# Mamba phase: new step schedule for tensor-engine groups, separate eviction steps on ScalarE, and shifted steps for state saves, layernorm, residual and delta work

A Trainium2 kernel in raw Bass, reviewed for correctness before it was run.

## The reference

~~~python
import numpy as np
import jax
import jax.numpy as jnp
def _softmax(x, axis=-1):
    return jax.nn.softmax(x, axis=axis)
def _gelu(x):
    return jax.nn.gelu(x, approximate=True)
def _silu(x):
    return jax.nn.silu(x)
def _sigmoid(x):
    return jax.nn.sigmoid(x)
def _layernorm(x, axis=-1, eps=1e-05):
    m = jnp.mean(x, axis=axis, keepdims=True)
    v = jnp.var(x, axis=axis, keepdims=True)
    return (x - m) / jnp.sqrt(v + eps)
def _scatter_add(tgt, idx, src, axis=0):
    return tgt.at[idx].add(src)
def _segment_sum(src, seg, n):
    return jax.ops.segment_sum(src, seg, n)
kernel_name = 'mk_adaln_d1_jaxref_r4_be863a'
def setup_inputs(seed: int=0):
    np.random.seed(seed)
    _w = jnp.asarray
    def _L0_attn_setup():
        import jax, jax.numpy as jnp
        import numpy as np
        HIDDEN = 256
        D_INNER = 512
        DT_RANK = 64
        STATE = 16
        KCONV = 4
        def _selective_scan(u, delta, A, B, C):
            deltaA = jnp.exp(delta[..., None] * A)
            dBu = (delta * u)[..., None] * B[:, :, None, :]
            deltaA_t = jnp.moveaxis(deltaA, 1, 0)
            dBu_t = jnp.moveaxis(dBu, 1, 0)
            C_t = jnp.moveaxis(C, 1, 0)
            def step(h, inp):
                dA_i, dBu_i, C_i = inp
                h = dA_i * h + dBu_i
                y = jnp.einsum('bdn,bn->bd', h, C_i)
                return (h, y)
            h0 = jnp.zeros(u.shape[:1] + u.shape[2:] + (A.shape[1],), dtype=u.dtype)
            _, ys = jax.lax.scan(step, h0, (deltaA_t, dBu_t, C_t))
            return jnp.moveaxis(ys, 0, 1)
        key = jax.random.key(seed)
        ks = jax.random.split(key, 9)
        s = lambda k, shape, sc=0.02: jax.random.normal(k, shape, dtype=jnp.float32) * sc
        return {'x': jax.random.normal(ks[0], (2, 256, HIDDEN), dtype=jnp.float32), 'in_proj_w': s(ks[1], (2 * D_INNER, HIDDEN)), 'conv_w': s(ks[2], (D_INNER, 1, KCONV), 0.2), 'conv_b': s(ks[3], (D_INNER,), 0.1), 'x_proj_w': s(ks[4], (DT_RANK + 2 * STATE, D_INNER)), 'dt_proj_w': s(ks[5], (D_INNER, DT_RANK), 0.1), 'dt_proj_b': s(ks[6], (D_INNER,), 0.1), 'A_log': s(ks[7], (D_INNER, STATE), 0.5), 'out_proj_w': s(ks[8], (HIDDEN, D_INNER))}
    _L0_attn_in = _L0_attn_setup()
    def _L0_ffn_setup():
        import jax, jax.numpy as jnp
        from jax import lax
        import numpy as np
        D = 256
        N = 8
        K = 2
        KS = 1
        H = 2 * D
        B, S = (2, 256)
        def _moe(x_BSD, Wg_DN, Wl1_ND2H, Wl2_NHD):
            b, s, d = x_BSD.shape
            x_MD = x_BSD.reshape(b * s, d)
            Nr = N - KS
            s_raw_MN = x_MD @ Wg_DN
            routed = jax.nn.softmax(s_raw_MN[:, :Nr].astype(jnp.float32), axis=-1)
            shared = jax.nn.softmax(s_raw_MN[:, Nr:].astype(jnp.float32), axis=-1)
            _, idx_MK = lax.top_k(routed, K - KS)
            mask = jnp.sum(jax.nn.one_hot(idx_MK, Nr, dtype=jnp.float32), axis=1)
            sel = routed * mask
            routed_n = sel / jnp.sum(sel, axis=-1, keepdims=True)
            shared_n = shared / jnp.sum(shared, axis=-1, keepdims=True)
            gates_MN = jnp.concatenate([routed_n, shared_n], axis=-1).astype(x_MD.dtype)
            def step(y_MD, inp):
                w1_D2H, w2_HD, g_M = inp
                z = x_MD @ w1_D2H
                a, bgate = jnp.split(z, 2, axis=-1)
                h = jax.nn.silu(bgate) * a
                return (y_MD + g_M[:, None] * (h @ w2_HD), None)
            y0 = jnp.zeros_like(x_MD)
            y_MD, _ = lax.scan(step, y0, (Wl1_ND2H, Wl2_NHD, gates_MN.T))
            return y_MD.reshape(b, s, d)
        key = jax.random.key(seed)
        k1, k2, k3, k4 = jax.random.split(key, 4)
        scale = 1.0 / np.sqrt(D).astype(np.float32)
        x = jax.random.normal(k1, (B, S, D), dtype=jnp.float32)
        Wg = jax.random.normal(k2, (D, N), dtype=jnp.float32) * scale
        Wl1 = jax.random.normal(k3, (N, D, 2 * H), dtype=jnp.float32) * scale
        Wl2 = jax.random.normal(k4, (N, H, D), dtype=jnp.float32) * scale
        return {'x_BSD': x, 'Wg_DN': Wg, 'Wl1_ND2H': Wl1, 'Wl2_NHD': Wl2}
    _L0_ffn_in = _L0_ffn_setup()
    _L0_c = _w((lambda *s: np.random.randn(*s).astype(np.float32) * 0.05)(4, 256))
    _L0_wmod = _w((lambda *s: np.random.randn(*s).astype(np.float32) * 0.05)(256, 6 * 256) * 256 ** (-0.5))
    _d = {'L0_attn_x': _L0_attn_in['x'], 'L0_attn_in_proj_w': _L0_attn_in['in_proj_w'], 'L0_attn_conv_w': _L0_attn_in['conv_w'], 'L0_attn_conv_b': _L0_attn_in['conv_b'], 'L0_attn_x_proj_w': _L0_attn_in['x_proj_w'], 'L0_attn_dt_proj_w': _L0_attn_in['dt_proj_w'], 'L0_attn_dt_proj_b': _L0_attn_in['dt_proj_b'], 'L0_attn_A_log': _L0_attn_in['A_log'], 'L0_attn_out_proj_w': _L0_attn_in['out_proj_w'], 'L0_ffn_Wg_DN': _L0_ffn_in['Wg_DN'], 'L0_ffn_Wl1_ND2H': _L0_ffn_in['Wl1_ND2H'], 'L0_ffn_Wl2_NHD': _L0_ffn_in['Wl2_NHD'], 'L0_c': _L0_c, 'L0_wmod': _L0_wmod}
    _x0 = _d['L0_attn_x']
    _d['L0_attn_x'] = jax.random.normal(jax.random.fold_in(jax.random.key(seed), 1), (4, 2048, 256), dtype=_x0.dtype)
    del _x0
    return _d
def reference(L0_attn_x, L0_attn_in_proj_w, L0_attn_conv_w, L0_attn_conv_b, L0_attn_x_proj_w, L0_attn_dt_proj_w, L0_attn_dt_proj_b, L0_attn_A_log, L0_attn_out_proj_w, L0_ffn_Wg_DN, L0_ffn_Wl1_ND2H, L0_ffn_Wl2_NHD, L0_c, L0_wmod):
    def _L0_attn_ref(x, in_proj_w, conv_w, conv_b, x_proj_w, dt_proj_w, dt_proj_b, A_log, out_proj_w):
        import jax, jax.numpy as jnp
        import numpy as np
        HIDDEN = 256
        D_INNER = 512
        DT_RANK = 64
        STATE = 16
        KCONV = 4
        def _selective_scan(u, delta, A, B, C):
            deltaA = jnp.exp(delta[..., None] * A)
            dBu = (delta * u)[..., None] * B[:, :, None, :]
            deltaA_t = jnp.moveaxis(deltaA, 1, 0)
            dBu_t = jnp.moveaxis(dBu, 1, 0)
            C_t = jnp.moveaxis(C, 1, 0)
            def step(h, inp):
                dA_i, dBu_i, C_i = inp
                h = dA_i * h + dBu_i
                y = jnp.einsum('bdn,bn->bd', h, C_i)
                return (h, y)
            h0 = jnp.zeros(u.shape[:1] + u.shape[2:] + (A.shape[1],), dtype=u.dtype)
            _, ys = jax.lax.scan(step, h0, (deltaA_t, dBu_t, C_t))
            return jnp.moveaxis(ys, 0, 1)
        b, l, _ = x.shape
        xr = x @ in_proj_w.T
        xs, res = jnp.split(xr, 2, axis=-1)
        xc = jnp.moveaxis(xs, 1, 2)
        xc = jax.lax.conv_general_dilated(xc, conv_w, window_strides=(1,), padding=[(KCONV - 1, 0)], feature_group_count=D_INNER, dimension_numbers=('NCH', 'OIH', 'NCH'))
        xc = xc + conv_b[None, :, None]
        xs = jnp.moveaxis(xc, 2, 1)
        xs = jax.nn.silu(xs)
        x_dbl = xs @ x_proj_w.T
        dt, B, C = jnp.split(x_dbl, [DT_RANK, DT_RANK + STATE], axis=-1)
        delta = jax.nn.softplus(dt @ dt_proj_w.T + dt_proj_b)
        A = -jnp.exp(A_log.astype(jnp.float32))
        y = _selective_scan(xs, delta, A, B, C)
        y = y * jax.nn.silu(res)
        return y @ out_proj_w.T
    def _L0_ffn_ref(x_BSD, Wg_DN, Wl1_ND2H, Wl2_NHD):
        import jax, jax.numpy as jnp
        from jax import lax
        import numpy as np
        D = 256
        N = 8
        K = 2
        KS = 1
        H = 2 * D
        B, S = (2, 256)
        def _moe(x_BSD, Wg_DN, Wl1_ND2H, Wl2_NHD):
            b, s, d = x_BSD.shape
            x_MD = x_BSD.reshape(b * s, d)
            Nr = N - KS
            s_raw_MN = x_MD @ Wg_DN
            routed = jax.nn.softmax(s_raw_MN[:, :Nr].astype(jnp.float32), axis=-1)
            shared = jax.nn.softmax(s_raw_MN[:, Nr:].astype(jnp.float32), axis=-1)
            _, idx_MK = lax.top_k(routed, K - KS)
            mask = jnp.sum(jax.nn.one_hot(idx_MK, Nr, dtype=jnp.float32), axis=1)
            sel = routed * mask
            routed_n = sel / jnp.sum(sel, axis=-1, keepdims=True)
            shared_n = shared / jnp.sum(shared, axis=-1, keepdims=True)
            gates_MN = jnp.concatenate([routed_n, shared_n], axis=-1).astype(x_MD.dtype)
            def step(y_MD, inp):
                w1_D2H, w2_HD, g_M = inp
                z = x_MD @ w1_D2H
                a, bgate = jnp.split(z, 2, axis=-1)
                h = jax.nn.silu(bgate) * a
                return (y_MD + g_M[:, None] * (h @ w2_HD), None)
            y0 = jnp.zeros_like(x_MD)
            y_MD, _ = lax.scan(step, y0, (Wl1_ND2H, Wl2_NHD, gates_MN.T))
            return y_MD.reshape(b, s, d)
        return _moe(x_BSD, Wg_DN, Wl1_ND2H, Wl2_NHD)
    x = L0_attn_x
    mod = (_silu(L0_c) @ L0_wmod).reshape(L0_c.shape[0], 6, 1, -1)
    sa, ca, ga, sb, cb, gb = (mod[:, 0], mod[:, 1], mod[:, 2], mod[:, 3], mod[:, 4], mod[:, 5])
    ga = (2 * (ga >= 0) - 1) * jnp.maximum(jnp.abs(ga), 0.25)
    gb = (2 * (gb >= 0) - 1) * jnp.maximum(jnp.abs(gb), 0.25)
    h = _layernorm(x, axis=-1) * (1 + ca) + sa
    x = x + ga * _L0_attn_ref(h, L0_attn_in_proj_w, L0_attn_conv_w, L0_attn_conv_b, L0_attn_x_proj_w, L0_attn_dt_proj_w, L0_attn_dt_proj_b, L0_attn_A_log, L0_attn_out_proj_w)
    h = _layernorm(x, axis=-1) * (1 + cb) + sb
    x = x + gb * _L0_ffn_ref(h, L0_ffn_Wg_DN, L0_ffn_Wl1_ND2H, L0_ffn_Wl2_NHD)
    return x
_drawn_inputs = setup_inputs
def setup_inputs(seed=0):
    import zlib
    import numpy as np
    out = dict(_drawn_inputs(seed))
    spreads = {}
    factors = {}
    for name, (base, spread) in spreads.items():
        noise = np.random.default_rng([zlib.crc32(name.encode()), seed]).standard_normal(out[name].shape)
        drawn = base * np.exp(spread * noise) if base else spread * noise
        out[name] = jnp.asarray(drawn.astype(out[name].dtype))
    for name, factor in factors.items():
        out[name] = (out[name] * factor).astype(out[name].dtype)
    return out
~~~

## The kernel before

This version passed the check below.

Parts that the change does not touch are left out, as marked.

~~~python
from contextlib import ExitStack
import concourse.bass as bass
from concourse import mybir
F32 = mybir.dt.float32
I32 = mybir.dt.int32
ALU = mybir.AluOpType
ACT = mybir.ActivationFunctionType
AX_X = mybir.AxisListType.X
P = 128
BATCH, SEQ, D = 4, 2048, 256
DI, DT_RANK, STATE, KCONV = 512, 64, 16, 4
NEXP, H = 8, 512
NR = NEXP - 1
T = 512
NCHUNK = BATCH * SEQ // T
CPB = SEQ // T
TT = T // P
KD = D // P
KI = DI // P
DS = 32
NSET = DI // DS
NF = P // DS
NG = STATE // NF
SPC = P // DS
RING = 8
ABANK = 3
NBANK = 2
EPS = 1e-5
BIG = 3.4028234e38
NTILE = BATCH * SEQ // P
SLOT_TILES = NTILE + NR - 1
DT_ROWS = DT_RANK + 1
PROJ = DT_ROWS + 2 * STATE
SHARED_SETS = (6, 7, 10, 11, 14, 15)
OWN_SETS = tuple(s for s in range(NSET) if s not in SHARED_SETS)
EMPTY = 1 << 20
# ... lines 37 to 39 left out
def setup_program(nc, ins, t, mod2_dram, gb_dram, wout_dram):
    with ExitStack() as ctx:
        sem = lambda n: ctx.enter_context(nc.semaphore(n))
        sb = lambda n, s: ctx.enter_context(nc.sbuf_tensor(n, s, F32))
# ... lines 44 to 47 left out
        pc = ctx.enter_context(nc.psum_tensor("pc", [P, 2 * KD, BATCH], F32))
        pr = ctx.enter_context(nc.psum_tensor("pr", [P, 2, 2, D], F32))
# ... lines 50 to 126 left out
                nc.vector.tensor_scalar(pos[:], pos[:], 2.0, -1.0, ALU.mult, ALU.add).then_inc(rows_step, 1)
                dve.wait_ge(rows_step, step + 3)
                nc.vector.tensor_scalar(rows[:, 2:4, :], rows[:, 2:4, :], 0.25, None, ALU.max).then_inc(rows_step, 1)
                dve.wait_ge(rows_step, step + 4)
                nc.vector.tensor_tensor(ga[:, b, :], rows[:, 2, :], pos[:, 0, :], ALU.mult)
                nc.vector.tensor_tensor(mod2[:, 2, b, :], rows[:, 3, :], pos[:, 1, :], ALU.mult).then_inc(rows_step, 1)
                step += 5
                dve.wait_ge(rows_step, step)
                nc.vector.tensor_tensor(w_ga[:, b], w_raw[:], ga[:, b:b + 1, :].to_broadcast([P, KI, D]), ALU.mult).then_inc(scaled, 1)
        @block.tensor
        def _(pe):
            pe.wait_ge(c_loaded, 2 * 16)
            pe.wait_ge(c_silu, 1)
            for n in range(2 * KD):
                for kc in range(KD):
                    last = nc.tensor.matmul(pc[:, n, :], wmod[:, kc, n * P:(n + 1) * P], cs[:, kc, :],
                                            start=(kc == 0), stop=(kc == KD - 1))
            last.then_inc(cols_ready, 1)
            pe.wait_ge(c_spread, 1)
            for b in range(BATCH):
                if b:
                    pe.wait_ge(row_kept, b)
                for n, part in enumerate((2, 5, 3, 4)):
                    for kc in range(KD):
                        last = nc.tensor.matmul(pr[:, n // 2, n % 2, :], csb[:, b, kc, :], wmod[:, kc, part * D:(part + 1) * D],
                                                start=(kc == 0), stop=(kc == KD - 1))
                last.then_inc(row_ready, 1)
def mamba_program(nc, ins, t, bc_dram, x1_dram, wout_dram):
    x_in = ins["x"].rearrange("(c t p) d -> c p t d", t=TT, p=P)
    x1_out = x1_dram.rearrange("(c t p) d -> c p t d", t=TT, p=P)
    with ExitStack() as ctx:
        sem = lambda n: ctx.enter_context(nc.semaphore(n))
        sb = lambda n, s: ctx.enter_context(nc.sbuf_tensor(n, s, F32))
        ps = lambda n, s: ctx.enter_context(nc.psum_tensor(n, s, F32))
        xin = sb("xin", [P, TT, D])
        hT = xin[:].rearrange("p t d -> p (t d)").rearrange("p (k t) -> p k t", k=KD)
        stats, mv = sb("stats", [P, TT, 6]), sb("mv", [P, TT, 2])
        var, mean, rstd, shift = (sb(n, [P, TT]) for n in ("var", "mean", "rstd", "shift"))
        xpad, us, res = t["xpad"], sb("us", [P, 2, KI, T]), sb("res", [P, 2, KI, T])
        xdbl = sb("xdbl", [PROJ, T])
        delta, xres = sb("delta", [P, KI, T]), sb("xres", [P, TT, D])
        d_rep, u_rep = sb("d_rep", [P, 2, KI, T]), sb("u_rep", [P, 2, 2, T])
        b_rep, c_rep = sb("b_rep", [P, 2, NG * T]), sb("c_rep", [P, 2, NG * T])
        hs = sb("hs", [P, RING, NG, T])
        state = t["state"]
        banks = [ps(f"bank{i}", [P, T]) for i in range(NBANK)]
        y_ps, u_ps, dA = ps("y_ps", [P, T]), ps("u_ps", [P, 2, T]), ps("dA", [P, ABANK, T])
        x_loaded, stats_ready, rstd_step, shift_ready, xn_ready = sem("x_loaded"), sem("stats_ready"), sem("rstd_step"), sem("shift_ready"), sem("xn_ready")
        ln_step, hT_ready = sem("ln_step"), sem("hT_ready")
        turned, xs_made, res_made, conv_made = sem("turned"), sem("xs_made"), sem("res_made"), sem("conv_made")
        xdbl_made, dt_made, db_made, out_made = sem("xdbl_made"), sem("dt_made"), sem("db_made"), sem("out_made")
        halo_ready = sem("halo_ready")
        xs_ready, us_pre, us_ready, res_pre, res_ready = sem("xs_ready"), sem("us_pre"), sem("us_ready"), sem("res_pre"), sem("res_ready")
        xdbl_ready, bc_kept, bc_loaded = sem("xdbl_ready"), sem("bc_kept"), sem("bc_loaded")
        abs_ready, exp_ready, log_ready, delta_ready, du_ready = sem("abs_ready"), sem("exp_ready"), sem("log_ready"), sem("delta_ready"), sem("du_ready")
        drep_loaded, urep_loaded = [sem("drep_loaded0"), sem("drep_loaded1")], [sem("urep_loaded0"), sem("urep_loaded1")]
        da_ready, u_made = sem("da_ready"), sem("u_made")
        dbu_own, dbu_shared, scan_done, state_saved, hc_ready = sem("dbu_own"), sem("dbu_shared"), sem("scan_done"), sem("state_saved"), sem("hc_ready")
        y_ready, yg_ready = sem("y_ready"), sem("yg_ready")
        held, wout_loaded = sem("held"), sem("wout_loaded")
        xres_loaded, x1_ready, x1_stored = sem("xres_loaded"), sem("x1_ready"), sem("x1_stored")
        block = ctx.enter_context(nc.Block())
        N_OWN, N_SHARED = len(OWN_SETS), len(SHARED_SETS)
        plan = {0: [("T", 0), ("T", 1), ("XS", 0)], 1: [("XS", 1), ("XS", 2)], 2: [("XS", 3)], 3: [("CV", 0), ("CV", 1)],
                4: [("OP", 0), ("CV", 2)], 5: [("CV", 3), ("OP", 1)], 7: [("RS", 0), ("RS", 1)], 8: [("XP", 0), ("RS", 2)],
                9: [("RS", 3), ("DT", 0), ("DT", 1)], 10: [("DT", 2), ("DT", 3)], 12: [("DB", 0), ("DB", 1)], 13: [("DB", 2), ("DB", 3)]}
        order = [g for s in range(NSET) for g in plan.get(s, [])]
        front, back = [g for g in order if g[0] != "OP"], [g for g in order if g[0] == "OP"]
        bank_of = {g: i % NBANK for i, g in enumerate(order)}
        SUM_AT, SILU_AT, SILU_RES_AT, EXP_AT, LOG_AT, STATS_AT, RSTD_AT, DU_AT, NORM_AT = 2, 6, 9, 10, 11, 11, 10, 12, 15
        SHARED_AT = {1: (6, 7), 5: (10, 11), 9: (14, 15)}
        made = {"T": turned, "XS": xs_made, "RS": res_made, "CV": conv_made, "XP": xdbl_made, "DT": dt_made, "DB": db_made, "OP": out_made}
        kept = {"T": hT_ready, "XS": xs_ready, "RS": res_pre, "CV": us_pre, "XP": xdbl_ready, "DT": abs_ready, "DB": delta_ready, "OP": x1_ready}
        many = {"T": KD, "XS": KI, "RS": KI, "CV": KI, "XP": 1, "DT": KI, "DB": KI, "OP": 2}
        known = lambda c: isinstance(c, int)
        def count(g, c):
            chunk = 0 if c is None else c + 1 if g in front else c - 1
            return many[g[0]] * chunk + g[1] + 1
        def take_bank(pe, g, c):
            same = lambda x: bank_of[x] == bank_of[g]
            is_there = lambda x, b: x in front if known(b) and b == 0 else x in back if known(b) and b >= NCHUNK - 1 else True
            if c is None:
                before = [(x, None) for x in front[:front.index(g)] if same(x)]
            else:
                ahead = back[:back.index(g)] if known(c) and c == NCHUNK else order[:order.index(g)]
                before = [(x, c) for x in ahead if same(x) and is_there(x, c)]
                if not before:
                    earlier = c - 1 if not (known(c) and c == 0) else None
                    seq = front if earlier is None else order
                    before = [(x, earlier) for x in seq if same(x) and (earlier is None or is_there(x, earlier))]
            if before:
                x, b = before[-1]
                pe.wait_ge(kept[x[0]], count(x, b))
            return banks[bank_of[g]]
        def read_bank(eng, g, c):
            eng.wait_ge(made[g[0]], count(g, c))
            return banks[bank_of[g]]
        def bodies(eng, body):
            body(0, 0)
            body(1, 1)
            with eng.Fori(2, NCHUNK - 1 - CPB, CPB) as c:
                for i in range(CPB):
                    body(c + i if i else c, (2 + i) % CPB)
            body(NCHUNK - 2, 2)
            body(NCHUNK - 1, 3)
        has_back = lambda c: not (known(c) and c == 0)
        has_front = lambda c: not (known(c) and c == NCHUNK - 1)
        has_ahead = lambda c: not (known(c) and c >= NCHUNK - 2)
        @block.sync
        def _(sp):
            def load_x(f):
                sp.dma_start(xin[:], x_in[f]).then_inc(x_loaded, 16)
            def load_w_out(b):
                sp.dma_start(t["w_out"][:], wout_dram[b]).then_inc(wout_loaded, 16)
            def spread_bc(f, par):
                sp.wait_ge(xdbl_ready, f + 1)
                sp.dma_start(bc_dram, xdbl[DT_ROWS:PROJ, :]).then_inc(bc_kept, 16)
                hold(sp, bc_kept, 16 * f + 16, held)
                if not known(f) or f >= 2:
                    sp.wait_ge(dbu_own, N_OWN * (f - 1))
                    sp.wait_ge(dbu_shared, N_SHARED * (f - 1))
                    sp.wait_ge(hc_ready, NSET * (f - 1))
                for n, rep in enumerate((b_rep, c_rep)):
                    for nf in range(NF):
                        r = n * STATE + nf * NG
                        sp.dma_start(rep[DS * nf:DS * nf + DS, par, :],
                                     bc_dram[r:r + NG, :].rearrange("n t -> (n t)").partition_broadcast(DS)).then_inc(bc_loaded, 16)
            def spread_delta(c, q):
                hold(sp, delta_ready, KI * (c + 1), held)
                if not (known(c) and c == 0 and q < 2):
                    hold(sp, da_ready, NG * (NSET * c + KI * (q - 1)), held)
                for nf in range(NF):
                    sp.dma_start(d_rep[DS * nf:DS * nf + DS, q % 2], delta[DS * q:DS * q + DS, :, :]).then_inc(drep_loaded[q % 2], 16)
            def spread_u(c, q, par):
                hold(sp, du_ready, c + 1, held)
                if q == 3:
                    hold(sp, dbu_shared, N_SHARED * c + 2, held)
                elif not (known(c) and c == 0):
                    hold(sp, dbu_shared, N_SHARED * c - (2 if q == 2 else 0), held)
                for nf in range(NF):
                    sp.dma_start(u_rep[DS * nf:DS * nf + DS, q % 2], us[DS * q:DS * q + DS, par, 2:4, :]).then_inc(urep_loaded[q % 2], 16)
            def body(c, m):
                par = m % 2
                spread_delta(c, 1)
                spread_u(c, 1, par)
                if has_back(c):
                    if not (known(c) and c == 1):
                        hold(sp, x1_stored, 16 * (c - 1), held)
                    sp.dma_start(xres[:], x_in[c - 1]).then_inc(xres_loaded, 16)
                spread_u(c, 2, par)
                spread_delta(c, 2)
                if has_back(c):
                    if m == 0:
                        hold(sp, out_made, 2 * c, held)
# ... lines 281 to 285 left out
                if has_ahead(c):
                    hold(sp, res_made, KI * (c + 2), held)
                    load_x(c + 2)
                if has_front(c):
                    spread_bc(c + 1, 1 - par)
                    spread_delta(c + 1, 0)
# ... lines 292 to 304 left out
        def _(pe):
            def group(g, c, f, par=0):
                kind, j = g
                ps_ = take_bank(pe, g, c)
                if kind == "T":
                    if j == 0:
                        pe.wait_ge(xn_ready, f + 1)
                    for tt in range(TT):
                        last = nc.tensor.transpose(ps_[:, tt * P:(tt + 1) * P], xin[:, tt, j * P:(j + 1) * P], t["ident"][:])
                elif kind in ("XS", "RS"):
                    col = j * P + (DI if kind == "RS" else 0)
                    pe.wait_ge(hT_ready, KD * f + KD)
                    for k in range(KD):
                        last = nc.tensor.matmul(ps_[:, :], t["w_in"][:, k, col:col + P], hT[:, k, :], start=(k == 0), stop=(k == KD - 1))
                elif kind == "CV":
                    pe.wait_ge(xs_ready, KI * f + j + 1)
                    for k in range(KCONV):
                        last = nc.tensor.matmul(ps_[:, :], t["w_conv"][:, j, k, :], xpad[:, j, k:k + T], start=(k == 0), stop=(k == KCONV - 1))
                elif kind == "XP":
                    pe.wait_ge(us_ready, f + 1)
                    for k in range(KI):
                        last = nc.tensor.matmul(ps_[0:PROJ, :], t["w_x"][:, k, :], us[:, 1 - par, k, :], start=(k == 0), stop=(k == KI - 1))
                elif kind in ("DT", "DB"):
                    pe.wait_ge(xdbl_ready, f + 1)
                    last = nc.tensor.matmul(ps_[:, :], t["w_dt"][:, j * P:(j + 1) * P], xdbl[0:DT_ROWS, :], start=True, stop=True)
                elif kind == "OP":
                    pe.wait_ge(yg_ready, KI * c)
                    if j == 0:
# ... lines 333 to 348 left out
            def sum_states(c, j):
                pe.wait_ge(hc_ready, NSET * c + SPC * (j + 1))
                if not (known(c) and c == 0 and j == 0):
                    pe.wait_ge(yg_ready, KI * c + j)
                for g in range(NG):
                    for q in range(SPC):
                        last = nc.tensor.matmul(y_ps[DS * q:DS * q + DS, :], t["gather"][:], hs[:, (SPC * j + q) % RING, g, :],
                                                start=(g == 0), stop=(g == NG - 1), skip_group_check=True,
                                                tile_position=(0, DS * q))
                last.then_inc(y_ready, 1)
            def body(c, m):
                par = m % 2
                for s in range(NSET):
                    if s + 2 in OWN_SETS:
                        spread_u(c, s + 2, par)
                    for g in plan.get(s, []):
                        if has_front(c) if g in front else has_back(c):
                            group(g, c, c + 1, par)
                    if s == SUM_AT and has_back(c):
                        sum_states(c - 1, KI - 1)
                    if s > SPC and s % SPC == SUM_AT:
                        sum_states(c, s // SPC - 1)
                    if s + 2 >= NSET and has_front(c):
                        spread_u(c + 1, s + 2 - NSET, 1 - par)
            for g in front:
                group(g, None, 0, 1)
# ... lines 375 to 381 left out
        def _(act):
            def halo(f, m):
                act.wait_ge(conv_made, KI * f)
                nc.scalar.activation(xpad[:, :, 0:KCONV - 1], t["none"][:] if m == 0 else xpad[:, :, T:T + KCONV - 1], ACT.Copy).then_inc(halo_ready, 1)
                act.wait_ge(halo_ready, f)
            def group(g, c, f, m, first=False):
                kind, j = g
                if kind in ("OP", "DB"):
                    return
                half, b = m % 2, f // CPB
                second = known(f) and f == 1
                if kind == "XS" and j == 0 and not first:
                    halo(f, m)
                ps_ = read_bank(act, g, c)
                if kind == "T":
                    if j == 0:
                        act.wait_ge(turned, KD * (f + 1))
                    nc.scalar.activation(hT[:, j, :], ps_[:, :], ACT.Identity, scale=t["ca"][:, j, bass.ds(b, 1)],
                                         bias=t["sa"][:, j, bass.ds(b, 1)]).then_inc(hT_ready, 1)
                elif kind == "XS":
                    nc.scalar.activation(xpad[:, j, KCONV - 1:], ps_[:, :], ACT.Copy).then_inc(xs_ready, 1)
                elif kind == "RS":
                    if j == 0 and not first and not second:
                        act.wait_ge(out_made, 2 * (f - 1))
                    nc.scalar.activation(res[:, half, j, :], ps_[:, :], ACT.Copy).then_inc(res_pre, 1)
                elif kind == "CV":
                    if j == 0 and not first and not second:
                        act.wait_ge(u_made, N_OWN * (f - 1))
                        act.wait_ge(urep_loaded[0], 16 * NF * (f - 1))
                        act.wait_ge(urep_loaded[1], 16 * NF * 2 * (f - 1))
                    nc.scalar.activation(us[:, half, j, :], ps_[:, :], ACT.Identity, bias=t["cb"][:, j:j + 1]).then_inc(us_pre, 1)
                elif kind == "XP":
                    if not first:
                        act.wait_ge(db_made, KI * f)
                        act.wait_ge(bc_kept, 16 * f)
                    nc.scalar.activation(xdbl[:, :], ps_[0:PROJ, :], ACT.Identity, bias=t["row_one"][0:PROJ, :]).then_inc(xdbl_ready, 1)
                elif kind == "DT":
                    if j == 0 and not first:
                        for i in range(2):
                            act.wait_ge(drep_loaded[i], 16 * NF * 2 * f)
                        act.wait_ge(du_ready, f)
                    nc.scalar.activation(delta[:, j, :], ps_[:, :], ACT.Abs).then_inc(abs_ready, 1)
            def exp_delta(f):
                act.wait_ge(abs_ready, KI * f + KI)
                nc.scalar.activation(delta[:], delta[:], ACT.Exp, scale=-1.0).then_inc(exp_ready, 1)
            def logs(f):
                act.wait_ge(exp_ready, f + 1)
                nc.scalar.activation(delta[:], delta[:], ACT.Ln, bias=1.0).then_inc(log_ready, 1)
            def silu_u(f, half):
                act.wait_ge(us_pre, KI * f + KI)
                nc.scalar.activation(us[:, half], us[:, half], ACT.Silu).then_inc(us_ready, 1)
            def silu_res(f, half):
                act.wait_ge(res_pre, KI * f + KI)
                nc.scalar.activation(res[:, half], res[:, half], ACT.Silu).then_inc(res_ready, 1)
            def normalize(f):
                act.wait_ge(shift_ready, f + 1)
                for tt in range(TT):
                    last = nc.scalar.activation(xin[:, tt, :], xin[:, tt, :], ACT.Identity, scale=rstd[:, tt:tt + 1], bias=shift[:, tt:tt + 1])
                last.then_inc(xn_ready, 1)
            def exps(c, s):
                q, j = divmod(s, KI)
                if j == 0:
                    act.wait_ge(drep_loaded[q % 2], 16 * NF * (2 * c + q // 2 + 1))
                for g in range(NG):
                    u = NG * s + g
                    if u >= ABANK:
                        act.wait_ge(scan_done, NG * NSET * c + u - ABANK + 1)
                    elif not (known(c) and c == 0):
                        last = max(v for v in range(NG * NSET) if v % ABANK == u)
                        act.wait_ge(scan_done, NG * NSET * (c - 1) + last + 1)
                    nc.scalar.activation(dA[:, u % ABANK, :], d_rep[:, q % 2, j, :], ACT.Exp, scale=t["a"][:, u:u + 1]).then_inc(da_ready, 1)
            def save(c, s):
                act.wait_ge(scan_done, NG * (NSET * c + s + 1))
                nc.scalar.activation(state[:, NG * s:NG * s + NG], hs[:, s % RING, :, T - 1], ACT.Copy).then_inc(state_saved, 1)
            def body(c, m):
                for s in range(NSET):
                    exps(c, s)
                    if s:
                        save(c, s - 1)
                    elif has_back(c):
                        save(c - 1, NSET - 1)
                    if has_front(c):
                        for g in plan.get(s, []):
                            group(g, c, c + 1, (m + 1) % CPB)
                        if s == SILU_AT:
                            silu_u(c + 1, (m + 1) % 2)
                        if s == SILU_RES_AT:
                            silu_res(c + 1, (m + 1) % 2)
                        if s == EXP_AT:
                            exp_delta(c + 1)
                        if s == LOG_AT:
                            logs(c + 1)
                    if s == NORM_AT and has_ahead(c):
                        normalize(c + 2)
            normalize(0)
            for g in front:
                if g == ("XP", 0):
                    silu_u(0, 0)
                group(g, None, 0, 0, first=True)
            exp_delta(0)
            logs(0)
            silu_res(0, 0)
            normalize(1)
            bodies(act, body)
            save(NCHUNK - 1, NSET - 1)
        @block.vector
        def _(dve):
            def layernorm(f):
                dve.wait_ge(x_loaded, 16 * f + 16)
                for tt in range(TT):
                    last = nc.vector.bn_stats(stats[:, tt, :], xin[:, tt, :])
                last.then_inc(ln_step, 1)
                hold(dve, ln_step, f + 1, held)
                if not (known(f) and f == 0):
                    hold(dve, xn_ready, f, held)
                for tt in range(TT):
                    last = nc.vector.bn_aggr(mv[:, tt, :], stats[:, tt, :])
                last.then_inc(stats_ready, 1)
            def add_delta(f, j, c):
                ps_ = read_bank(dve, ("DB", j), c)
                if j == 0:
                    dve.wait_ge(log_ready, f + 1)
                nc.vector.scalar_tensor_tensor(out=delta[:, j, :], in0=ps_[:, :], scalar=0.0, in1=delta[:, j, :],
                                               op0=ALU.max, op1=ALU.add).then_inc(delta_ready, 1)
            def states_in(c, s, par):
                i = OWN_SETS.index(s)
                dve.wait_ge(u_made, N_OWN * c + i + 1)
                if s % KI == 0 and not (known(c) and c == 0 and s < RING):
                    dve.wait_ge(y_ready, SPC * c + (s - RING) // KI + 1)
                if s == 0:
                    dve.wait_ge(bc_loaded, 16 * 2 * NF * (c + 1))
                nc.vector.tensor_tensor(hs[:, s % RING], u_ps[:, i % 2, :].unsqueeze(1).to_broadcast([P, NG, T]),
                                        b_rep[:, par, :].rearrange("p (g t) -> p g t", g=NG), ALU.mult).then_inc(dbu_own, 1)
            def scan_set(c, s, m):
                if s in OWN_SETS:
                    dve.wait_ge(dbu_own, N_OWN * c + OWN_SETS.index(s) + 1)
                else:
                    dve.wait_ge(dbu_shared, N_SHARED * c + SHARED_SETS.index(s) + 1)
                if m:
                    dve.wait_ge(state_saved, NSET * (c - 1) + s + 1)
                for g in range(NG):
                    u = NG * s + g
                    dve.wait_ge(da_ready, NG * NSET * c + u + 1)
                    nc.vector.tensor_tensor_scan(hs[:, s % RING, g, :], dA[:, u % ABANK, :], hs[:, s % RING, g, :], state[:, u:u + 1] if m else 0.0,
                                                 ALU.mult, ALU.add).then_inc(scan_done, 1)
            def gate_y(c, j, half):
                dve.wait_ge(y_ready, KI * c + j + 1)
                if j == 0:
                    dve.wait_ge(res_ready, c + 1)
                nc.vector.tensor_tensor(res[:, half, j, :], y_ps[:], res[:, half, j, :], ALU.mult).then_inc(yg_ready, 1)
            def residual(c, j):
                ps_ = read_bank(dve, ("OP", j), c)
                if j == 0:
                    dve.wait_ge(xres_loaded, 16 * c)
                nc.vector.tensor_tensor(xres[:, 2 * j:2 * j + 2, :], ps_[:].rearrange("p (h d) -> p h d", h=2), xres[:, 2 * j:2 * j + 2, :],
                                        ALU.add).then_inc(x1_ready, 1)
            def body(c, m):
                par = m % 2
                states_in(c, 0, par)
                for s in range(NSET):
                    if s + 1 in OWN_SETS and (s + 1) % KI:
                        states_in(c, s + 1, par)
                    scan_set(c, s, m)
                    if s + 1 in OWN_SETS and (s + 1) % KI == 0:
                        states_in(c, s + 1, par)
                    if has_ahead(c) and s == STATS_AT:
                        layernorm(c + 2)
                    if has_back(c) and s == 3:
                        gate_y(c - 1, SPC - 1, 1 - par)
                    if has_back(c) and s in (5, 6):
                        residual(c, s - 5)
                    if s > SPC and s % SPC == 3:
                        gate_y(c, s // SPC - 1, par)
                    if has_front(c) and s in (12, 13):
                        add_delta(c + 1, 2 * (s - 12), c)
                        add_delta(c + 1, 2 * (s - 12) + 1, c)
            layernorm(0)
            for j in range(KI):
                add_delta(0, j, None)
            layernorm(1)
            bodies(dve, body)
            gate_y(NCHUNK - 1, KI - 1, 1)
            residual(NCHUNK, 0)
            residual(NCHUNK, 1)
        @block.gpsimd
        def _(pool):
            def rsqrt(f):
                hold(pool, stats_ready, f + 1, held)
                nc.gpsimd.tensor_scalar(var[:], mv[:, :, 1], EPS, None, ALU.add).then_inc(rstd_step, 1)
                nc.gpsimd.tensor_scalar(mean[:], mv[:, :, 0], -1.0, None, ALU.mult).then_inc(rstd_step, 1)
                hold(pool, rstd_step, 3 * f + 2, held)
                nc.gpsimd.tensor_tensor(rstd[:], var[:], t["mhalf"][:, 0:TT], ALU.pow).then_inc(rstd_step, 1)
                hold(pool, rstd_step, 3 * f + 3, held)
                nc.gpsimd.tensor_tensor(shift[:], mean[:], rstd[:], ALU.mult).then_inc(shift_ready, 1)
            def weigh_u(f, half):
                hold(pool, delta_ready, KI * (f + 1), held)
                pool.wait_ge(us_ready, f + 1)
                pool.wait_ge(xdbl_made, f + 1)
                nc.gpsimd.tensor_tensor(us[:, half], delta[:], us[:, half], ALU.mult).then_inc(du_ready, 1)
            def states_in(c, s, par):
                i = SHARED_SETS.index(s)
                q, j = divmod(s, KI)
                hold(pool, urep_loaded[q % 2], 16 * NF * (c + 1 if q == 2 else 2 * c + (q + 1) // 2), held)
                if not (known(c) and c == 0 and s < RING):
                    pool.wait_ge(y_ready, SPC * c + q - 1)
                nc.gpsimd.tensor_tensor(hs[:, s % RING], u_rep[:, q % 2, j - 2, :].unsqueeze(1).to_broadcast([P, NG, T]),
                                        b_rep[:, par, :].rearrange("p (g t) -> p g t", g=NG), ALU.mult).then_inc(dbu_shared, 1)
            def weigh_states(c, s, par):
                hold(pool, state_saved, NSET * c + s + 1, held)
                if s == 0:
                    pool.wait_ge(bc_loaded, 16 * 2 * NF * (c + 1))
                nc.gpsimd.tensor_tensor(hs[:, s % RING, :, :], hs[:, s % RING, :, :],
                                        c_rep[:, par, :].rearrange("p (g t) -> p g t", g=NG), ALU.mult).then_inc(hc_ready, 1)
            def body(c, m):
                par = m % 2
                for s in range(NSET):
                    weigh_states(c, s, par)
                    for n in SHARED_AT.get(s, ()):
                        states_in(c, n, par)
                    if s == RSTD_AT and has_ahead(c):
                        rsqrt(c + 2)
                    if s == DU_AT and has_front(c):
                        weigh_u(c + 1, 1 - par)
            rsqrt(0)
            weigh_u(0, 0)
            rsqrt(1)
            bodies(pool, body)
def shared_program(nc, ins, t, mod2_dram, x1_dram, rows_dram, slots_dram):
    x1_in = x1_dram.rearrange("(c t p) d -> c p t d", t=TT, p=P)
    rows_out = rows_dram.rearrange("(c t p) (w d) -> w c p t d", t=TT, p=P, w=2)
    with ExitStack() as ctx:
        sem = lambda n: ctx.enter_context(nc.semaphore(n))
        sb = lambda n, s, dt=F32: ctx.enter_context(nc.sbuf_tensor(n, s, dt))
        ps = lambda n, s: ctx.enter_context(nc.psum_tensor(n, s, F32))
        mod2, wg = sb("mod2_sb", [P, 3, BATCH, D]), sb("wg_sb", [P, KD, NEXP])
        w1s, w2s = sb("w1s", [P, KD, 2 * H]), sb("w2s", [P, KI, D])
        x1, h2, h2T = sb("x1_sb", [P, 2, TT, D]), sb("h2", [P, 2, TT, D]), sb("h2T", [P, 2, KD, T])
        stats, mv, var, rstd = sb("stats2", [P, TT, 6]), sb("mv2", [P, TT, 2]), sb("var2", [P, TT]), sb("rstd2", [P, TT])
        gs = sb("gs", [P, 6, TT])
# ... lines 621 to 814 left out
def routing_program(nc, t, slots_dram):
    NE = NTILE * NR
    with ExitStack() as ctx:
        sem = lambda n: ctx.enter_context(nc.semaphore(n))
        sb = lambda n, s, dt=F32: ctx.enter_context(nc.sbuf_tensor(n, s, dt))
# ... lines 820 to 827 left out
        prefix, total = (ctx.enter_context(nc.psum_tensor(n, [P, NTILE, NR], F32)) for n in ("prefix", "total"))
# ... lines 829 to 919 left out
def experts_program(nc, t, rows_dram, gb_dram, out):
    NB, AHEAD = 6, 4
    with ExitStack() as ctx:
        sem = lambda n: ctx.enter_context(nc.semaphore(n))
        sb = lambda n, s, dt=F32: ctx.enter_context(nc.sbuf_tensor(n, s, dt))
        ps = lambda n, s: ctx.enter_context(nc.psum_tensor(n, s, F32))
# ... lines 926 to 936 left out
        N = SLOT_TILES
# ... lines 938 to 1067 left out
def build(nc, ins, out):
    dram = lambda n, s: nc.dram_tensor(n, s, F32, kind="Internal").ap()
    mod2_dram = dram("mod2_rows", [P, 3, BATCH, D])
    gb_dram, rows_dram = dram("gb_rows", [BATCH, D]), dram("token_rows", [BATCH * SEQ, 2 * D])
    slots_dram = nc.dram_tensor("slots_list", [P * SLOT_TILES, 2], I32, kind="Internal").ap()
    bc_dram, x1_dram = dram("bc_rows", [2 * STATE, T]), dram("x1", [BATCH * SEQ, D])
    wout_dram = dram("w_out_rows", [BATCH, P, KI, D])
    with ExitStack() as ctx:
        sb = lambda n, s: ctx.enter_context(nc.sbuf_tensor(n, s, F32))
        keep = {"ident": sb("ident", [P, P]), "mhalf": sb("mhalf", [P, 8])}
        with ExitStack() as inner:
            sb = lambda n, s: inner.enter_context(nc.sbuf_tensor(n, s, F32))
            t = keep | {
                "gather": sb("gather", [P, DS]), "spread": sb("spread", [P, NF, DS]), "state": sb("state", [P, NSET * NG]), "xpad": sb("xpad", [P, KI, T + KCONV - 1]),
                "a": sb("a", [P, NSET * NG]), "cw": sb("cw", [P, KI, KCONV]), "cb": sb("cb", [P, KI]), "row_one": sb("row_one", [P, 1]),
                "w_in": sb("w_in", [P, KD, 2 * DI]), "w_x": sb("w_x", [P, KI, PROJ]), "w_dt": sb("w_dt", [DT_ROWS, DI]),
                "w_out": sb("w_out", [P, KI, D]), "w_conv": sb("w_conv", [P, KI, KCONV, P]), "sa": sb("sa", [P, KD, BATCH]),
# ... lines 1085 to 1087 left out
        with ExitStack() as inner:
            sb = lambda n, s, dt=F32: inner.enter_context(nc.sbuf_tensor(n, s, dt))
# ... lines 1090 to 1094 left out
def laid_out(x):
# ... lines 1096 to 1099 left out
    return {
# ... lines 1101 to 1104 left out
        "w_dt": c(np.concatenate([a["L0_attn_dt_proj_w"].T, a["L0_attn_dt_proj_b"][None]])),
        "a_cols": c(a["L0_attn_A_log"].reshape(KI, SPC, DS, NF, NG).transpose(3, 2, 1, 0, 4).reshape(P, NSET * NG)),
        "w_out": c(by_group(a["L0_attn_out_proj_w"].T)), "wg": c(a["L0_ffn_Wg_DN"]), "w1": c(a["L0_ffn_Wl1_ND2H"]), "w2": c(a["L0_ffn_Wl2_NHD"]),
        "c": c(a["L0_c"].reshape(BATCH, KD, P).transpose(2, 1, 0)), "wmod": c(a["L0_wmod"]),
    }
def kernel(**inputs):
# ... lines 1111 to 1114 left out
    ins = {k[3:]: nc.dram_tensor(k, v.shape, mybir.dt.from_np(v.dtype), kind="ExternalInput").ap() for k, v in arrays.items()}
    out = nc.dram_tensor("out", [BATCH * SEQ, D], F32, kind="ExternalOutput").ap()
# ... lines 1117 to 1120 left out
~~~

## The change

The change re-times the software pipeline of the Mamba phase, in which the front half of chunk c+1 and the back half of chunk c-1 run between the 16 scan steps of chunk c. TensorE groups get a new `plan`. ScalarE drains their banks from a separate `evict` table, usually one step later, so that it waits less on matmuls just issued. The residual projection brackets the first `RS` group, and the remaining `RS` groups fill later steps. The state save moves in front of the last exponential of each set, and the SiLU, Ln, statistics and delta steps move to suit.

~~~diff
--- before.py
+++ after.py
@@ -186,15 +186,19 @@
         held, wout_loaded = sem("held"), sem("wout_loaded")
         xres_loaded, x1_ready, x1_stored = sem("xres_loaded"), sem("x1_ready"), sem("x1_stored")
         block = ctx.enter_context(nc.Block())
         N_OWN, N_SHARED = len(OWN_SETS), len(SHARED_SETS)
-        plan = {0: [("T", 0), ("T", 1), ("XS", 0)], 1: [("XS", 1), ("XS", 2)], 2: [("XS", 3)], 3: [("CV", 0), ("CV", 1)],
-                4: [("OP", 0), ("CV", 2)], 5: [("CV", 3), ("OP", 1)], 7: [("RS", 0), ("RS", 1)], 8: [("XP", 0), ("RS", 2)],
-                9: [("RS", 3), ("DT", 0), ("DT", 1)], 10: [("DT", 2), ("DT", 3)], 12: [("DB", 0), ("DB", 1)], 13: [("DB", 2), ("DB", 3)]}
+        plan = {0: [("T", 0), ("T", 1)], 1: [("XS", 0), ("XS", 1)], 2: [("XS", 2), ("XS", 3)], 3: [("CV", 0)], 4: [("CV", 1), ("CV", 2)],
+                5: [("CV", 3), ("OP", 0)], 6: [("RS", 0), ("OP", 1)], 7: [("XP", 0)], 8: [("DT", 0), ("DT", 1)], 9: [("DT", 2), ("DT", 3)],
+                10: [("RS", 1)], 11: [("DB", 0), ("DB", 1)], 12: [("DB", 2), ("DB", 3)], 13: [("RS", 2), ("RS", 3)]}
+        evict = {1: [("T", 0), ("T", 1)], 2: [("XS", 0), ("XS", 1)], 3: [("XS", 2), ("XS", 3)], 4: [("CV", 0)], 5: [("CV", 1), ("CV", 2)],
+                 6: [("CV", 3)], 7: [("RS", 0)], 8: [("XP", 0)], 9: [("DT", 0), ("DT", 1)], 10: [("DT", 2), ("DT", 3)], 11: [("RS", 1)],
+                 14: [("RS", 2), ("RS", 3)]}
+        RESIDUAL_AT, DELTA_AT = {6: (0,), 7: (1,)}, {11: (0, 1), 12: (2, 3)}
         order = [g for s in range(NSET) for g in plan.get(s, [])]
         front, back = [g for g in order if g[0] != "OP"], [g for g in order if g[0] == "OP"]
         bank_of = {g: i % NBANK for i, g in enumerate(order)}
-        SUM_AT, SILU_AT, SILU_RES_AT, EXP_AT, LOG_AT, STATS_AT, RSTD_AT, DU_AT, NORM_AT = 2, 6, 9, 10, 11, 11, 10, 12, 15
+        SUM_AT, SILU_AT, SILU_RES_AT, EXP_AT, LOG_AT, STATS_AT, RSTD_AT, DU_AT, NORM_AT = 2, 7, 15, 10, 10, 12, 12, 12, 15
         SHARED_AT = {1: (6, 7), 5: (10, 11), 9: (14, 15)}
         made = {"T": turned, "XS": xs_made, "RS": res_made, "CV": conv_made, "XP": xdbl_made, "DT": dt_made, "DB": db_made, "OP": out_made}
         kept = {"T": hT_ready, "XS": xs_ready, "RS": res_pre, "CV": us_pre, "XP": xdbl_ready, "DT": abs_ready, "DB": delta_ready, "OP": x1_ready}
         many = {"T": KD, "XS": KI, "RS": KI, "CV": KI, "XP": 1, "DT": KI, "DB": KI, "OP": 2}
@@ -443,8 +447,13 @@
                 if j == 0:
                     act.wait_ge(drep_loaded[q % 2], 16 * NF * (2 * c + q // 2 + 1))
                 for g in range(NG):
                     u = NG * s + g
+                    if g == NG - 1:
+                        if s:
+                            save(c, s - 1)
+                        elif has_back(c):
+                            save(c - 1, NSET - 1)
                     if u >= ABANK:
                         act.wait_ge(scan_done, NG * NSET * c + u - ABANK + 1)
                     elif not (known(c) and c == 0):
                         last = max(v for v in range(NG * NSET) if v % ABANK == u)
@@ -455,14 +464,10 @@
                 nc.scalar.activation(state[:, NG * s:NG * s + NG], hs[:, s % RING, :, T - 1], ACT.Copy).then_inc(state_saved, 1)
             def body(c, m):
                 for s in range(NSET):
                     exps(c, s)
-                    if s:
-                        save(c, s - 1)
-                    elif has_back(c):
-                        save(c - 1, NSET - 1)
                     if has_front(c):
-                        for g in plan.get(s, []):
+                        for g in evict.get(s, []):
                             group(g, c, c + 1, (m + 1) % CPB)
                         if s == SILU_AT:
                             silu_u(c + 1, (m + 1) % 2)
                         if s == SILU_RES_AT:
@@ -547,15 +552,16 @@
                     if has_ahead(c) and s == STATS_AT:
                         layernorm(c + 2)
                     if has_back(c) and s == 3:
                         gate_y(c - 1, SPC - 1, 1 - par)
-                    if has_back(c) and s in (5, 6):
-                        residual(c, s - 5)
+                    if has_back(c):
+                        for j in RESIDUAL_AT.get(s, ()):
+                            residual(c, j)
                     if s > SPC and s % SPC == 3:
                         gate_y(c, s // SPC - 1, par)
-                    if has_front(c) and s in (12, 13):
-                        add_delta(c + 1, 2 * (s - 12), c)
-                        add_delta(c + 1, 2 * (s - 12) + 1, c)
+                    if has_front(c):
+                        for j in DELTA_AT.get(s, ()):
+                            add_delta(c + 1, j, c)
             layernorm(0)
             for j in range(KI):
                 add_delta(0, j, None)
             layernorm(1)
~~~

## The check

The check is the build for the chip, then a run in the instruction-level simulator with its race detector on. The run must end, and the outputs must be finite and agree with the reference within bounds. The ways it can end:

A. it passes
B. a data race: two accesses to the same memory (SBUF, PSUM or DRAM) that nothing orders, a PSUM bank conflict among them
C. a semaphore race: a wait that different increments can meet, or an increment or clear that is not ordered with a wait and can change what the wait sees
D. deadlock or hang: instructions wait on each other for ever, whether the build finds the cycle, the simulator stops, or the run times out
E. NaN or inf turns up in an output or on the way
F. wrong values: finite, but they differ from the reference by more than the check allows
G. a read of memory that was never written or still holds another tile's data, or an access out of bounds
H. the build refuses the kernel: no space, an operand or instruction that the hardware rules do not allow, or a check of the builder such as low-precision accumulation
I. the chip stops the program with an error

## The review, before the run

**Banks under the new order.** `order` has 25 groups and `bank_of` is the index mod 2. The tail is XP0 (13, bank 1), DT0–DT3 (14–17), RS1 (18, bank 0), DB0 (19, bank 1), DB1 (20, bank 0), DB2 (21, bank 1), DB3 (22, bank 0), RS2 (23, bank 1), RS3 (24, bank 0). The old tail was RS2, RS3, DT0–DT3, DB0–DB3. In the new one, two `RS` groups follow the `DB` groups.

**Prologue, the place that deserves the least trust.** TensorE runs `for g in front: group(g, None, 0, 1)`. ScalarE walks the same `front`, and only after the loop runs `exp_delta(0)` and `logs(0)`. The change left both untouched.

- TensorE up to DB1: DB0 needs DT3 kept (`abs_ready` 4) and DB1 needs RS1 kept (`res_pre` 2). Both arrive.
- TensorE at DB2: `take_bank` finds DB0 as the last user of bank 1 and waits for `delta_ready` ≥ 1.
- VectorE: `add_delta(0, 0, None)` passes `db_made` ≥ 1, then stops at `dve.wait_ge(log_ready, f + 1)`, which is 1.
- ScalarE: it evicts through RS1, returns at once for DB0–DB3, then reaches RS2. `read_bank` waits for `res_made` ≥ 3, but TensorE has made only RS0 and RS1, so the value is 2.
- `log_ready` is incremented only in `logs`, which ScalarE reaches after RS2 and RS3.

The cycle is: TensorE DB2 waits for VectorE, VectorE waits for ScalarE's `logs(0)`, ScalarE waits for TensorE's RS2, and RS2 stands behind DB2. The Trainium skill's "Trainium Architecture — The Big Picture" says each engine has its own instruction stream and engines synchronise only through semaphores, so nothing breaks the cycle. In the old order ScalarE's last prologue wait for a TensorE group was DT3, which needs no `DB` bank.

**Chunk body, a second cycle.** In `body(0, 0)`, VectorE at s = 12 calls `layernorm(c + 2)` before `add_delta(c + 1, 2, c)`.

- `layernorm(2)` waits for `x_loaded` ≥ 48.
- SyncE issues `load_x(2)` only after `hold(sp, res_made, KI * (c + 2), held)`, that is 8.
- The eighth increment is RS3 at TensorE step 13. RS2 stands before it and waits for DB2's bank, `delta_ready` ≥ 4 + 3 = 7.
- That is the `add_delta` behind the blocked `layernorm`.

Previously all `RS` groups were issued by step 9, before the `DB` groups. Repairing the prologue alone would therefore not be enough.

**Checked and found safe.**
- State save: before exponential g = 3, `save(c, s - 1)` needs `scan_done` NG·(NSET·c + s). Those scans need only exponentials already issued. `save` is a closure defined before `body` runs.
- Steps 5–7: RS0 needs CV3 kept and ScalarE does that at step 6. OP1 needs OP0 kept, by `residual` at VectorE step 6. ScalarE's RS0 wait `out_made` ≥ 2c needs OP1, which does not wait for RS0's bank.
- `silu_u` at step 7 precedes the XP0 eviction at step 8, and XP0 waits for `us_ready`.
- The step-10 evictions precede `exp_delta` and `logs` at step 10. DB0 starts at TensorE step 11.
- `evict` lists every front group except `DB` once, in the relative order of `plan`, so the cumulative counts match.
- Bank reuse still goes through `kept` and `made`, so no new unordered bank access appears.
- Shapes, operands, allocations and arithmetic are unchanged, so there is no new space, NaN or bounds risk.

The program stops before the first scan step, so any numerical effect comes too late to matter.

Chances: A 2%, B 1%, C 1%, D 94%, E 0%, F 1%, G 0%, H 1%, I 0%.

Forecast: D

## The result

The version deadlocked.

~~~text
DeadlockException: Deadlock detected!
simulate(): machine quiescent with 25 timeline(s) still parked — deadlock:
  core 0 I-1163: parked on SemWait { wait: SyncWait { sync_type: semaphore, id: 143, ant_name: Some("delta_ready"), wait_mode: sem_ge_imm, wait_value: Some(1), wait_reg: None }, receive_overhead_ns: 12 }
  core 0 I-12550: parked on DeviceAcquire { device: Engine { engine: Activation, component: WAIT_STAGE }, role: OTHER, parts: DeviceParts { mask: 65535, mode: 0 } }
  core 0 I-12551: parked on DeviceAcquire { device: Engine { engine: Activation, component: WAIT_STAGE }, role: OTHER, parts: DeviceParts { mask: 65535, mode: 0 } }
  core 0 I-12552: parked on DeviceAcquire { device: Engine { engine: Activation, component: WAIT_STAGE }, role: OTHER, parts: DeviceParts { mask: 65535, mode: 0 } }
  core 0 I-12553: parked on DeviceAcquire { device: Engine { engine: Activation, component: ISSUE_QUEUE }, role: OTHER, parts: DeviceParts { mask: 65535, mode: 0 } }
  core 0 I-279: parked on SemWait { wait: SyncWait { sync_type: semaphore, id: 125, ant_name: Some("res_made"), wait_mode: sem_ge_imm, wait_value: Some(4), wait_reg: None }, receive_overhead_ns: 0 }
  core 0 I-3066: parked on SemWait { wait: SyncWait { sync_type: semaphore, id: 125, ant_name: Some("res_made"), wait_mode: sem_ge_imm, wait_value: Some(3), wait_reg: None }, receive_overhead_ns: 8 }
  core 0 I-3068: parked on DeviceAcquire { device: Engine { engine: Activation, component: WAIT_STAGE }, role: OTHER, parts: DeviceParts { mask: 65535, mode: 0 } }
  core 0 I-3070: parked on DeviceAcquire { device: Engine { engine: Activation, component: WAIT_STAGE }, role: OTHER, parts: DeviceParts { mask: 65535, mode: 0 } }
  core 0 I-3072: parked on DeviceAcquire { device: Engine { engine: Activation, component: WAIT_STAGE }, role: OTHER, parts: DeviceParts { mask: 65535, mode: 0 } }
  core 0 I-3074: parked on DeviceAcquire { device: Engine { engine: Activation, component: WAIT_STAGE }, role: OTHER, parts: DeviceParts { mask: 65535, mode: 0 } }
  core 0 I-3076: parked on DeviceAcquire { device: Engine { engine: Activation, component: WAIT_STAGE }, role: OTHER, parts: DeviceParts { mask: 65535, mode: 0 } }
  core 0 I-5824: parked on SemWait { wait: SyncWait { sync_type: semaphore, id: 142, ant_name: Some("log_ready"), wait_mode: sem_ge_imm, wait_value: Some(1), wait_reg: None }, receive_overhead_ns: 7 }
  core 0 I-5826: parked on DeviceAcquire { device: Engine { engine: DVE, component: WAIT_STAGE }, role: OTHER,
~~~

## The repair

A later version passed the same check. Against the failing version:

~~~diff
--- before.py
+++ after.py
@@ -181,29 +181,30 @@
         abs_ready, exp_ready, log_ready, delta_ready, du_ready = sem("abs_ready"), sem("exp_ready"), sem("log_ready"), sem("delta_ready"), sem("du_ready")
         drep_loaded, urep_loaded = [sem("drep_loaded0"), sem("drep_loaded1")], [sem("urep_loaded0"), sem("urep_loaded1")]
         da_ready, u_made = sem("da_ready"), sem("u_made")
         dbu_own, dbu_shared, scan_done, state_saved, hc_ready = sem("dbu_own"), sem("dbu_shared"), sem("scan_done"), sem("state_saved"), sem("hc_ready")
         y_ready, yg_ready = sem("y_ready"), sem("yg_ready")
         held, wout_loaded = sem("held"), sem("wout_loaded")
         xres_loaded, x1_ready, x1_stored = sem("xres_loaded"), sem("x1_ready"), sem("x1_stored")
         block = ctx.enter_context(nc.Block())
         N_OWN, N_SHARED = len(OWN_SETS), len(SHARED_SETS)
-        plan = {0: [("T", 0), ("T", 1)], 1: [("XS", 0), ("XS", 1)], 2: [("XS", 2), ("XS", 3)], 3: [("CV", 0)], 4: [("CV", 1), ("CV", 2)],
-                5: [("CV", 3), ("OP", 0)], 6: [("RS", 0), ("OP", 1)], 7: [("XP", 0)], 8: [("DT", 0), ("DT", 1)], 9: [("DT", 2), ("DT", 3)],
-                10: [("RS", 1)], 11: [("DB", 0), ("DB", 1)], 12: [("DB", 2), ("DB", 3)], 13: [("RS", 2), ("RS", 3)]}
-        evict = {1: [("T", 0), ("T", 1)], 2: [("XS", 0), ("XS", 1)], 3: [("XS", 2), ("XS", 3)], 4: [("CV", 0)], 5: [("CV", 1), ("CV", 2)],
-                 6: [("CV", 3)], 7: [("RS", 0)], 8: [("XP", 0)], 9: [("DT", 0), ("DT", 1)], 10: [("DT", 2), ("DT", 3)], 11: [("RS", 1)],
-                 14: [("RS", 2), ("RS", 3)]}
-        RESIDUAL_AT, DELTA_AT = {6: (0,), 7: (1,)}, {11: (0, 1), 12: (2, 3)}
+        plan = {0: [("T", 0), ("T", 1)], 1: [("XS", 0), ("XS", 1)], 2: [("XS", 2), ("XS", 3)], 3: [("CV", 0), ("CV", 1)],
+                4: [("OP", 0), ("CV", 2)], 5: [("OP", 1), ("CV", 3)], 6: [("RS", 0), ("RS", 1)], 7: [("XP", 0), ("RS", 2)],
+                8: [("DT", 0), ("DT", 1)], 9: [("DT", 2), ("DT", 3)], 10: [("RS", 3)], 11: [("DB", 0), ("DB", 1)],
+                12: [("DB", 2), ("DB", 3)]}
+        evict = {1: [("T", 0), ("T", 1)], 2: [("XS", 0), ("XS", 1)], 3: [("XS", 2), ("XS", 3)], 4: [("CV", 0), ("CV", 1)],
+                 5: [("CV", 2)], 6: [("CV", 3)], 7: [("RS", 0), ("RS", 1)], 8: [("XP", 0), ("RS", 2)], 9: [("DT", 0), ("DT", 1)],
+                 10: [("DT", 2), ("DT", 3)], 11: [("RS", 3)]}
+        RESIDUAL_AT, DELTA_AT = {5: (0,), 6: (1,)}, {12: (0, 1), 13: (2, 3)}
         order = [g for s in range(NSET) for g in plan.get(s, [])]
         front, back = [g for g in order if g[0] != "OP"], [g for g in order if g[0] == "OP"]
         bank_of = {g: i % NBANK for i, g in enumerate(order)}
-        SUM_AT, SILU_AT, SILU_RES_AT, EXP_AT, LOG_AT, STATS_AT, RSTD_AT, DU_AT, NORM_AT = 2, 7, 15, 10, 10, 12, 12, 12, 15
+        SUM_AT, SILU_AT, SILU_RES_AT, EXP_AT, LOG_AT, STATS_AT, RSTD_AT, DU_AT, NORM_AT = 2, 6, 14, 10, 10, 13, 13, 13, 15
         SHARED_AT = {1: (6, 7), 5: (10, 11), 9: (14, 15)}
         made = {"T": turned, "XS": xs_made, "RS": res_made, "CV": conv_made, "XP": xdbl_made, "DT": dt_made, "DB": db_made, "OP": out_made}
         kept = {"T": hT_ready, "XS": xs_ready, "RS": res_pre, "CV": us_pre, "XP": xdbl_ready, "DT": abs_ready, "DB": delta_ready, "OP": x1_ready}
         many = {"T": KD, "XS": KI, "RS": KI, "CV": KI, "XP": 1, "DT": KI, "DB": KI, "OP": 2}
         known = lambda c: isinstance(c, int)
         def count(g, c):
             chunk = 0 if c is None else c + 1 if g in front else c - 1
             return many[g[0]] * chunk + g[1] + 1
         def take_bank(pe, g, c):
@@ -477,20 +478,21 @@
                         if s == LOG_AT:
                             logs(c + 1)
                     if s == NORM_AT and has_ahead(c):
                         normalize(c + 2)
             normalize(0)
             for g in front:
                 if g == ("XP", 0):
                     silu_u(0, 0)
                 group(g, None, 0, 0, first=True)
-            exp_delta(0)
-            logs(0)
+                if g == ("DT", KI - 1):
+                    exp_delta(0)
+                    logs(0)
             silu_res(0, 0)
             normalize(1)
             bodies(act, body)
             save(NCHUNK - 1, NSET - 1)
         @block.vector
         def _(dve):
             def layernorm(f):
                 dve.wait_ge(x_loaded, 16 * f + 16)
                 for tt in range(TT):
~~~

## Which parts matter

Each of these was run through the same check:

- only the part of the repair at lines 190 to 196 (from `plan = {0: [("T", 0), ("T", 1)], 1: [("XS", 0), ("XS", 1)], 2: [("XS",`) of the failing version: passed the check
- only the part of the repair at lines 200 to 200 (from `SUM_AT, SILU_AT, SILU_RES_AT, EXP_AT, LOG_AT, STATS_AT, RSTD_AT, DU_AT`) of the failing version: deadlocked, as before
- only the part of the repair at lines 486 to 487 (from `exp_delta(0)`) of the failing version: deadlocked, as before

## Why

The failing version hangs in the prologue of the Mamba phase, because the new `plan` puts `RS2` and `RS3` behind all four `DB` groups. The prologue walks the same `front` list, which is derived from `plan`.

With 25 groups in `order` and `bank_of` the index mod 2, the tail of `front` is DT3 (bank 1), RS1 (0), DB0 (1), DB1 (0), DB2 (1), DB3 (0), RS2 (1), RS3 (0).

Each engine's position, in its own code order:

- **TensorE** runs `group(g, None, 0, 1)` over `front`. At DB2, `take_bank` finds DB0 as the last earlier user of bank 1 and waits for `delta_ready` ≥ 1. RS2 stands later in the same stream. The message shows `delta_ready` with value 1.
- **VectorE** makes that increment in `add_delta(0, 0, None)`. Before it comes `dve.wait_ge(log_ready, f + 1)`, which is 1. The message shows `log_ready` with value 1.
- **ScalarE** makes `log_ready` in `logs(0)`, which comes after the whole `front` loop. In the loop it returns at once for DB0 to DB3. It then waits in `read_bank` for RS2, with count 2 + 1 = 3. The message shows `res_made` with value 3.
- TensorE's third `res_made` increment is RS2, behind the parked DB2. The ring is closed.

The other parked entry, `res_made` with value 4, cannot get its fourth increment either, since RS3 stands behind RS2. The instruction behind it is not identified by the printed lines. The `WAIT_STAGE` and `ISSUE_QUEUE` entries appear to be instructions queued behind the waiters.

A second ring lies further on, in `body(0, 0)`. At s = 12 VectorE calls `layernorm(c + 2)` before `add_delta(c + 1, 2, c)`. That layernorm needs `load_x(2)`, which waits for `res_made` ≥ 8. The eighth increment is RS3. RS2 stands before RS3 and needs `delta_ready` ≥ 7 for DB2's bank, and that is the `add_delta` behind the parked layernorm. The failing run stopped before reaching it.

**What the repair does.** The part at lines 190 to 196 passes alone, so it is the cure. It places every `RS` group before DB0. In the prologue ScalarE's last wait for a TensorE group is then RS3, whose bank was last used by DT2 and is freed by `abs_ready`. ScalarE reaches `logs(0)`, VectorE adds delta, and DB2 gets its bank. In `body(0, 0)`, `res_made` reaches 8 without any `delta_ready` increment of chunk 1, so the layernorm may precede the delta step. This removes both rings and takes no wait call out of the code.

The move of `exp_delta(0)` and `logs(0)` to just after DT3, alone, still deadlocked. By reading, it opens the prologue ring and leaves the second one, which fits. The message of that run is not shown, so its stopping place is inferred.

The constants at line 200, alone, still deadlocked. In the printed lines they are used only inside the `body` functions, so they do not touch the prologue. By reading, `STATS_AT` 13 puts the layernorm after the delta step at 12 and would open the second ring. Constants and prologue move together, with the failing `plan`, were not run.

The passing hunk also rewrites `evict`, `RESIDUAL_AT` and `DELTA_AT`. No run separates these from `plan`. By reading, `evict` and `RESIDUAL_AT` have no part in either ring, and the separate eviction table and the moved state save were kept by the repair.

## On a chip

A chip would hang too: the three engines wait on semaphores whose increments stand behind each other's waits, and nothing in that ring depends on timing. This rests on the code and on the Trainium skill's "Debugging Trainium Hangs", which names an unsatisfiable set of semaphore waits as a cause of kernel hangs.

## The review in hindsight

The review named the cause and the right letter. The deciding step was to walk the unchanged prologue with the new `front` order instead of only the steady body: "`read_bank` waits for `res_made` ≥ 3, but TensorE has made only RS0 and RS1". All three waits of its ring appear in the message with the values it worked out: `delta_ready` 1, `log_ready` 1 and `res_made` 3.

It also found the ring in `body(0, 0)` and said "Repairing the prologue alone would therefore not be enough". The run of the prologue part alone deadlocked, which agrees, though that run's message is not shown.

## What to carry to other kernels

When a schedule table is reordered, walk every place that uses the table, the prologue included, since steps that are interleaved in the body may run in another order there. For each group that reuses a bank, name the engine that frees the bank and check that everything that engine needs is issued before the group, in each engine's own order. If one point is repaired, look for a second ring: here the prologue move alone still deadlocked, and the reordered plan with its eviction, residual and delta tables passed without the other two parts.
